# Second-layer tail: own rows added on the tensor engine, ELU read straight from PSUM, and one-hot scaling split between the vector and scalar engines

A Trainium2 kernel in raw Bass, reviewed for correctness before it was run.

## The reference

~~~python
import numpy as np
import jax
import jax.numpy as jnp
def _softmax(x, axis=-1):
    return jax.nn.softmax(x, axis=axis)
def _gelu(x):
    return jax.nn.gelu(x, approximate=True)
def _silu(x):
    return jax.nn.silu(x)
def _sigmoid(x):
    return jax.nn.sigmoid(x)
def _layernorm(x, axis=-1, eps=1e-05):
    m = jnp.mean(x, axis=axis, keepdims=True)
    v = jnp.var(x, axis=axis, keepdims=True)
    return (x - m) / jnp.sqrt(v + eps)
def _scatter_add(tgt, idx, src, axis=0):
    return tgt.at[idx].add(src)
def _segment_sum(src, seg, n):
    return jax.ops.segment_sum(src, seg, n)
kernel_name = 'mk_adj_preln_d2_adj_r2_2c888b'
def setup_inputs(seed: int=0):
    np.random.seed(seed)
    _w = jnp.asarray
    def _rec_inputs():
        import jax
        import jax.numpy as jnp
        _gk = jax.random.key(seed)
        x = -0.001003 + 1 * jax.random.normal(jax.random.fold_in(_gk, 1), (6144, 128), jnp.float32)
        _a = jax.random.bernoulli(jax.random.fold_in(_gk, 2), 0.000325521, (6144, 6144))
        adj = _a.astype(jnp.int32)
        return (x, adj)
    x, adj = _rec_inputs()
    def _L0_gnn_setup():
        import jax, jax.numpy as jnp
        import numpy as np
        M = 6144
        N = 6144
        D = 128
        TEMPERATURE = 0.07
        NEG_PAD = jnp.float32(-2 ** 32 + 1)
        key = jax.random.key(seed)
        k1, k2, k3, k4 = jax.random.split(key, 4)
        xx_anchor = jax.random.normal(k1, (M, D), dtype=jnp.float32)
        inp = jax.random.normal(k2, (N, D), dtype=jnp.float32)
        adj = (jax.random.uniform(k3, (M, N)) < 0.002).astype(jnp.int32)
        limit = jnp.sqrt(6.0 / (D + D)).astype(jnp.float32)
        weight = jax.random.uniform(k4, (D, D), minval=-limit, maxval=limit, dtype=jnp.float32)
        return {'xx_anchor': xx_anchor, 'input': inp, 'adj': adj, 'weight': weight}
    _L0_gnn_all = _L0_gnn_setup()
    _L0_gnn_in = {k: v for k, v in _L0_gnn_all.items() if k in ('input', 'weight')}
    del _L0_gnn_all
    def _L1_gnn_setup():
        import jax, jax.numpy as jnp
        import numpy as np
        N = 4096
        IN = 128
        OUT = 128
        THR = 0.0001
        ALPHA = 0.2
        NEG = -1000000000.0
        key = jax.random.key(seed)
        k1, k2, k3, k4 = jax.random.split(key, 4)
        inp = jax.random.normal(k1, (N, IN), jnp.float32)
        W = jax.random.normal(k2, (IN, OUT), jnp.float32) * (1.414 * np.sqrt(2.0 / (IN + OUT)))
        a = jax.random.normal(k3, (2 * OUT, 1), jnp.float32) * (1.414 * np.sqrt(2.0 / (2 * OUT + 1)))
        adj = jax.random.randint(k4, (N, N), 0, 2, jnp.int32)
        return {'input': inp, 'W': W, 'a': a, 'adj': adj, 'M': N}
    _L1_gnn_all = _L1_gnn_setup()
    _L1_gnn_in = {k: v for k, v in _L1_gnn_all.items() if k in ('W', 'a')}
    del _L1_gnn_all
    return {'x': x, 'adj': adj, 'L0_gnn_input': _L0_gnn_in['input'], 'L0_gnn_weight': _L0_gnn_in['weight'], 'L1_gnn_W': _L1_gnn_in['W'], 'L1_gnn_a': _L1_gnn_in['a']}
def reference(x, adj, L0_gnn_input, L0_gnn_weight, L1_gnn_W, L1_gnn_a):
    import jax
    import jax.numpy as jnp
    def _L0_gnn_ref(xx_anchor, input, adj, weight):
        import jax, jax.numpy as jnp
        import numpy as np
        M = 6144
        N = 6144
        D = 128
        TEMPERATURE = 0.07
        NEG_PAD = jnp.float32(-2 ** 32 + 1)
        anchor_adj = jnp.einsum('md,de,ne->mn', xx_anchor, weight, input)
        scores = jnp.where(adj > 0, anchor_adj, NEG_PAD)
        atten = jax.nn.softmax(scores / TEMPERATURE, axis=1)
        return atten @ input
    def _L1_gnn_ref(input, W, a, adj, M):
        import jax, jax.numpy as jnp
        import numpy as np
        N = 4096
        IN = 128
        OUT = 128
        THR = 0.0001
        ALPHA = 0.2
        NEG = -1000000000.0
        h = input @ W
        a_src = a[:OUT, 0]
        a_dst = a[OUT:, 0]
        e = jax.nn.leaky_relu((h[:M] @ a_src)[:, None] + (h @ a_dst)[None, :], negative_slope=ALPHA)
        valid = (adj[:M] > 0) & (h.sum(axis=1) != 0)[None, :]
        att = jax.nn.softmax(jnp.where(valid, e, NEG), axis=1)
        att = jnp.where(valid, att, 0.0)
        L = valid.sum(axis=1).astype(h.dtype)
        top = att.max(axis=1)
        attention = jnp.where(att >= THR, att, 0.0) * L[:, None]
        attention = jnp.where((top > THR)[:, None], attention, 0.0)
        h_prime = attention @ h
        return jax.nn.elu(h[:M] + h_prime)
    h = jnp.maximum(_layernorm(x, axis=-1), 0.0)
    x = x + _L0_gnn_ref(h, L0_gnn_input, adj, L0_gnn_weight)
    h = jnp.maximum(_layernorm(x, axis=-1), 0.0)
    x = x + _L1_gnn_ref(h, L1_gnn_W, L1_gnn_a, adj, 6144)
    return x
_drawn_inputs = setup_inputs
def setup_inputs(seed=0):
    import zlib
    import numpy as np
    out = dict(_drawn_inputs(seed))
    spreads = {}
    factors = {}
    for name, (base, spread) in spreads.items():
        noise = np.random.default_rng([zlib.crc32(name.encode()), seed]).standard_normal(out[name].shape)
        drawn = base * np.exp(spread * noise) if base else spread * noise
        out[name] = jnp.asarray(drawn.astype(out[name].dtype))
    for name, factor in factors.items():
        out[name] = (out[name] * factor).astype(out[name].dtype)
    return out
~~~

## The kernel before

This version passed the check below.

Parts that the change does not touch are left out, as marked.

~~~python
import concourse.bass as bass
from concourse import mybir
import itertools
from contextlib import ExitStack
F32 = mybir.dt.float32
BF16 = mybir.dt.bfloat16
I32 = mybir.dt.int32
U32 = mybir.dt.uint32
U8 = mybir.dt.uint8
F8 = mybir.dt.float8e4
ALU = mybir.AluOpType
ACT = mybir.ActivationFunctionType
AX = mybir.AxisListType.X
P = 128
EPS = 1e-5
TEMPERATURE = 0.07
NEG_PAD = float(-2 ** 32 + 1)
NEG = -1000000000.0
THR = 0.0001
ALPHA = 0.2
RSQRT_SEED = float(0x5F3759DF)
LIMIT = 0
# ... lines 23 to 44 left out
def dense_path(nc, x, adj, inp, w0, w1, a, out):
    N, D = x.shape
    T = N // P
    C = 512
    NC = N // C
    Q = C // P
# ... lines 51 to 54 left out
    with ExitStack() as ctx:
        def sb(name, shape, dt=F32):
            return ctx.enter_context(nc.sbuf_tensor("d_" + name, shape, dt))
        def sem(name):
            return ctx.enter_context(nc.semaphore("d_" + name))
# ... lines 60 to 94 left out
        def pb(name):
            return ctx.enter_context(nc.psum_tensor("d_" + name, [P, C], F32))
# ... lines 97 to 311 left out
        with nc.Block() as block:
# ... lines 313 to 340 left out
            def _(act):
                with act.Fori(0, T) as t:
# ... lines 343 to 348 left out
                    nc.scalar.copy(keys_t[:, bass.ds(t * P, P)], sm_ps[:, 0:P]).then_inc(parts_kept, 1)
                    nc.scalar.copy(src_all[:, bass.ds(t, 1)], sm_ps[:, 2 * P:2 * P + 1]).then_inc(parts_kept, 1)
                    act.wait_ge(parts_kept, 2 * t + 2)
        attention(1)
        stored = sem("stored")
        with nc.Block() as block:
            @block.sync
            def _(sp):
                sp.dma_start(out_v, x_all[:]).then_inc(stored, 16)
                sp.wait_ge(stored, 16)
def fast_path(nc, x, adj, inp, w0, w1, a, out, overflow):
    N, D = x.shape
    T = N // P
    B = 4
    SIZES = [B] * (T // B)
    PART = 16
    NB = len(SIZES)
    FROM = [sum(SIZES[:b]) for b in range(NB)]
    FOLD = 512
    BLOCKS = N // FOLD
    G = 3
    THIRD = N // G
    TB = THIRD // FOLD
    RING = 5
    QUARTERS = 4
    NKEY = QUARTERS * 8
    LEVELS = 3
    SLOTS = 16
    BG = B * G
    LW = 2 * SLOTS + 1
    LP = LW + 1
    FEW = 4
    REC = D + 3
    BIAS_E = 127
    FAR = 1e30
    KEY_BITS = 9
    SMALL = 448
    PIECES = 3
    RW = PIECES * SLOTS
    GAP = 512.0
    Q = 8
    NQ = T // Q
    QG = Q * G
    PK = 3 * PIECES + 1
    inp_v = inp.rearrange("(p t) d -> p t d", p=P)
    a_v = a.rearrange("(k d) o -> d (k o)", k=2)
    tables = [nc.dram_tensor(f"table{g}", [THIRD, REC], F32, kind="Internal").ap() for g in range(G)]
# ... lines 396 to 404 left out
    with ctx:
        def sb(name, shape, dt=F32):
            return ctx.enter_context(nc.sbuf_tensor(name, shape, dt))
        def sem(name):
            return ctx.enter_context(nc.semaphore(name))
        def bank(name):
            return ctx.enter_context(nc.psum_tensor(name, [P, 512], F32))
# ... lines 412 to 418 left out
        E = [E0[:]] + [arena[:, i * T * REC:(i + 1) * T * REC].rearrange("p (t c) -> p t c", c=REC) for i in range(2)]
# ... lines 420 to 451 left out
        X = sb("X", [P, 2, BG, D])
# ... lines 453 to 508 left out
        K = [bank("K0"), bank("K1")]
        SA, SB = bank("SA"), bank("SB")
# ... lines 511 to 522 left out
        ws_kept, mean_kept, inp_summed, empty_r, mean_added, RT_r = (sem(s) for s in (
            "ws_kept", "mean_kept", "inp_summed", "empty_r", "mean_added", "RT_r"))
        signed, folded, keys_used = sem("signed"), sem("folded"), sem("keys_used")
        deg_r, pref_r, R_r, lists_r, lists_kept = sem("deg_r"), sem("pref_r"), sem("R_r"), sem("lists_r"), sem("lists_kept")
        idx_r = sem("idx_r")
        X_r = [sem(f"X_r{b}") for b in range(NB)]
        spread_r, spread_used = sem("spread_r"), sem("spread_used")
        so_r, rows_r, centred, ex_r, p_r, pe_r, d_r, exp_e_r, RTp_r = (sem(s) for s in (
            "so_r", "rows_r", "centred", "ex_r", "p_r", "pe_r", "d_r", "exp_e_r", "RTp_r"))
        att_r, ln_r, ln_x_r = sem("att_r"), sem("ln_r"), sem("ln_x_r")
        hid_r, hid_turned, hid_kept, h_r, h_kept, rec_r = (sem(s) for s in (
            "hid_r", "hid_turned", "hid_kept", "h_r", "h_kept", "rec_r"))
        table_stored = [sem("table_stored0"), sem("table_stored1")]
        hx_r, hx_turned, hx_kept, g_made, g_high, g3_r = (sem(s) for s in (
            "hx_r", "hx_turned", "hx_kept", "g_made", "g_high", "g3_r"))
        over_r, over_sum = sem("over_r"), sem("over_sum")
        E_r = [[sem(f"E{g}_r{i}") for i in range(NQ)] for g in range(G)]
        h2_r = [sem("h2_r0"), sem("h2_r1")]
        take_r, rows2_r, cen2, ex2_r, pk_r, shares2_r, d2_r, exp2_e_r, RTp2_r, att2_r, z_r, e_r, out_r, out_stored = (
            sem(s) for s in ("take_r", "rows2_r", "cen2", "ex2_r", "pk_r", "shares2_r", "d2_r", "exp2_e_r", "RTp2_r",
                             "att2_r", "z_r", "e_r", "out_r", "out_stored"))
        def tiles(b):
            return bass.ds(FROM[b], SIZES[b])
        def edges(b):
            return bass.ds(FROM[b] * G, SIZES[b] * G)
        def wait(eng, s, value):
            if value > 0:
                eng.wait_ge(s, value)
        def x_of(b):
            return X_late if b == NB - 1 else X[:, b % 2]
        def att_of(b):
            return {NB - 2: K[1], NB - 1: K[0]}.get(b, W1)
        def small_of(b):
            return SA[:, SMALL:SMALL + 3 * SIZES[b]]
        def cols(bank_, b):
            return bank_[:, 0:SIZES[b] * D].rearrange("p (b m) -> p b m", m=D)
        def quads(bank_):
            return bank_[:].rearrange("p (b m) -> p b m", b=B)
        X_flat = X[:].rearrange("p q e d -> p (q e d)")
        def late(start):
            return X_flat[:, start:start + B * D].rearrange("p (b d) -> p b d", d=D)
        RTp2 = [RTp[:], X_flat[:, 0:BG * P].rearrange("p (e r) -> p e r", r=P)]
        z = [late(BG * P), late(BG * P + B * D)]
        zr = [late(BG * P + 2 * B * D), hid[:]]
        h2 = [hs[:, q, :, 0:D] for q in range(2)]
        sel = [b[:, 0:QG * RW].rearrange("p (t g c s) -> p t g c s", t=Q, g=G, c=PIECES) for b in (
            g3[:].rearrange("p c b d -> p (c b d)"), below[:].rearrange("p e r -> p (e r)"))]
        cand_w = cand[:].rearrange("p b l e -> p (b l e)")
        above_w = above[:].rearrange("p g b s -> p (g b s)")
        sm = code_f[:, 112:112 + B]
        sc2, vm2, ex2 = (cand_w[:, i * Q * SLOTS:(i + 1) * Q * SLOTS].rearrange("p (t s) -> p t s", s=SLOTS)
                         for i in range(3))
        pk, pk_w = (above_w[:, i * Q * 3:(i + 1) * Q * 3].rearrange("p (t k) -> p t k", k=3) for i in range(2))
        pk3 = above_w[:, 48:48 + Q * PK // 2].bitcast(BF16).rearrange("p (t k) -> p t k", k=PK)
        u_e = above_w[:, 96:96 + QG].rearrange("p (t g) -> p t g", g=G)
        x2_e, w_e = above_w[:, 120:120 + QG], above_w[:, 144:144 + QG]
        m3 = code_f[:, 0:3 * QG].rearrange("p (e k) -> p e k", k=3)
        nval, sm2 = code_f[:, 80:80 + Q], code_f[:, 96:96 + Q]
        RPARTS = [sum((SIZES[k] * G + 3) // 4 for k in range(b)) for b in range(NB + 1)]
        def parts_of(b):
            return RPARTS[b + 1] - RPARTS[b]
        S2 = [W0, W1]
        S3 = [SA, SB]
        att2 = [K[0], K[1], G0, G1]
        def halves(j):
            return [b for b in range(NB) if FROM[b] // B == j]
        def rows4(j):
            return bass.ds(j * B, B)
        def rows8(i):
            return bass.ds(i * Q, Q)
        def edges8(i):
            return bass.ds(i * QG, QG)
        with nc.Block() as block:
            @block.sync
            def _(sp):
# ... lines 598 to 600 left out
                for n in range(NB):
                    for u in range(SIZES[n]):
                        for third in range(G):
                            load = (FROM[n] + u) * G + third
                            wait(sp, signed, load - RING + 1)
                            sp.dma_start(ring[:, load % RING, :],
                                         rows_of(adj, n)[:, u, third * THIRD:(third + 1) * THIRD]
                                         ).then_inc(adj_loaded[load % RING], 16)
                            if load == RING - 1:
                                sp.dma_start(w_sb[:, 0, :], w0).then_inc(w_loaded, 16)
                                sp.dma_start(w_sb[:, 1, :], w1).then_inc(w_loaded, 16)
                                sp.dma_start(a_sb[:, 0:2], a_v, allow_slow_non_contiguous=True).then_inc(w_loaded, 16)
                                full = (NB - 2) * B
                                sp.dma_start(x_all[:, 0:full, :].rearrange("p (b j) d -> p b j d", j=B),
                                             x[0:full * P, :].rearrange("(b p j) d -> p b j d", p=P, j=B)
                                             ).then_inc(x_loaded, 16)
                                for b in (NB - 2, NB - 1):
                                    sp.dma_start(x_all[:, tiles(b), :], rows_of(x, b)).then_inc(x_loaded, 16)
                            if load == 2 * RING - 1:
                                sp.dma_start(inp_sb, inp_v).then_inc(inp_loaded, 16)
                    if n >= 4:
                        store(n - 4)
                for b in range(NB - 4, NB):
                    store(b)
                for q in range(2):
                    sp.wait_ge(table_stored[q], 16 * len(range(q, NB, 2)))
                def own(j):
                    for b in halves(j):
                        at = FROM[b] - j * B
                        sp.dma_start(hs[:, j % 2, at:at + SIZES[b], :], table_of(b)).then_inc(h2_r[j % 2], 16)
                own(0)
                own(1)
                for j in range(T // B):
                    if j + 2 < T // B:
                        sp.wait_ge(z_r, j + 1)
                        own(j + 2)
                    sp.wait_ge(out_r, j + 1)
                    for b in halves(j):
                        sp.dma_start(rows_of(out, b), x_all[:, tiles(b), :]).then_inc(out_stored, 16)
                sp.wait_ge(out_stored, 16 * NB)
            @block.gpsimd
            def _(pool):
                link = Chain(pool, pool_chain)
                pool.memset(half_c[:], -0.5)
                pool.memset(bits[:], 0.0)
                pool.memset(key_one[:], 0.0)
                link(pool.memset(key_add[:], 0.0))
                for b in range(BLOCKS):
                    last = pool.affine_select(out=bits[:, b, :], in_=bits[:, b, :], compare_op=ALU.not_equal,
                                       fill=float(FOLD // 2 << b), base=0, pattern=[[-1, P]], channel_multiplier=1)
                link(last)
                link(pool.memset(key_one[0:1, :], 1.0))
                link(pool.memset(key_one[32:33, :], 1.0))
                link(pool.memset(key_add[0:1, :], float(FOLD // 2 << BLOCKS)))
                pool.iota(key_add[32:33, :], pattern=[[1, FOLD]], base=-(FOLD // 2), channel_multiplier=0,
                          allow_small_or_imprecise_dtypes=True).then_inc(key_const, 1)
                pool.wait_ge(key_const, 1)
                pool.memset(ident[:], 0.0)
# ... lines 659 to 680 left out
                pool.iota(slot_of[:], pattern=[[0, BG], [-1, SLOTS]], base=0, channel_multiplier=1,
                          allow_small_or_imprecise_dtypes=True).then_inc(pool_const, 1)
                pool.wait_ge(pool_const, 1)
                link.reset()
                def neighbours(b, first, last):
                    pool.wait_ge(idx_r, b + 1)
                    if b < NB - 1:
                        wait(pool, att_r, b - 1)
                    for e in range(first, last):
                        at = FROM[b] * G + e
# ... lines 691 to 717 left out
                def third_stored(g):
                    for q in range(2):
                        pool.wait_ge(table_stored[q], 16 * len(range(q, last_of(g) + 1, 2)))
                EARLY = 8
                for n in range(1, NB):
# ... lines 723 to 752 left out
            def _(act):
                link = Chain(act, act_chain)
                act.wait_ge(key_const, 1)
                def convert(n, c):
                    load = FROM[n] * G + c
                    act.wait_ge(adj_loaded[load % RING], (load // RING + 1) * 16)
                    wait(act, folded, load - RING + 1)
                    nc.scalar.activation(sign[:, load % RING, :], ring[:, load % RING, :], ACT.Sign, bias=half_c[:],
                                         scale=1.0, saturate=False).then_inc(signed, 1)
                def hidden_x(b):
                    act.wait_ge(ln_x_r, (FROM[b] + SIZES[b] - 1) // PART + 1)
                    wait(act, hx_turned, b)
                    for t in range(SIZES[b]):
                        tile = FROM[b] + t
# ... lines 767 to 769 left out
                def keep_turned_x(b):
                    act.wait_ge(hx_turned, b + 1)
                    wait(act, g_made, b)
                    nc.scalar.copy(hx_t[:, 0:SIZES[b]], cols(W0, b)).then_inc(hx_kept, 1)
                def keep_high(b):
                    act.wait_ge(g_made, b + 1)
                    wait(act, spread_r, FROM[b])
                    nc.scalar.copy(g3[:, 0, 0:SIZES[b]], cols(W0, b)).then_inc(g_high, 1)
                def keep_R(b):
                    for i in range(0, SIZES[b] * G, 4):
                        width = min(4, SIZES[b] * G - i)
                        act.wait_ge(R_made, RPARTS[b] + i // 4 + 1)
                        nc.scalar.copy(R_all[:, bass.ds(FROM[b] * G + i, width), :],
                                       one_hot_bank(i // 4)[:, 0:width * P].rearrange("p (e r) -> p e r", r=P),
                                       saturate=False).then_inc(R_r, 1)
                def keep_RT(b):
                    for i in range(0, SIZES[b] * G, 4):
                        width = min(4, SIZES[b] * G - i)
                        act.wait_ge(RT_made, RPARTS[b] + i // 4 + 1)
                        nc.scalar.copy(RT_all[:, bass.ds(FROM[b] * G + i, width), :],
                                       one_hot_bank(parts_of(b) + i // 4)[:, 0:width * P].rearrange("p (e r) -> p e r", r=P),
                                       saturate=False).then_inc(RT_r, 1)
                def keep_h(b):
                    act.wait_ge(h_r, b + 1)
                    wait(act, table_stored[b % 2], 16 * (b // 2))
                    nc.scalar.copy(hs[:, b % 2, 0:SIZES[b], 0:D], cols(W1, b)).then_inc(h_kept, 1)
                def exponent(b):
                    act.wait_ge(centred, b + 1)
                    nc.scalar.activation(ex[:, 0:SIZES[b]], sc[:, 0:SIZES[b]], ACT.Exp, bias=zero_c[:],
                                         scale=1.0 / TEMPERATURE).then_inc(ex_r, 1)
                def exponent_of_edges(b):
                    act.wait_ge(d_r, b + 1)
                    nc.scalar.activation(x_e[:, 0:SIZES[b] * G], d_e[:, 0:SIZES[b] * G], ACT.Exp, bias=zero_c[:],
                                         scale=1.0 / TEMPERATURE).then_inc(exp_e_r, 1)
                def hidden(b):
                    act.wait_ge(ln_r, b + 1)
                    wait(act, hid_turned, b)
                    for t in range(SIZES[b]):
                        last = nc.scalar.activation(hid[:, t, :], x_all[:, FROM[b] + t, :], ACT.Relu,
                                                    bias=shift[:, t:t + 1], scale=rstd[:, t:t + 1])
                    last.then_inc(hid_r, 1)
                def keep_turned(b):
                    act.wait_ge(hid_turned, b + 1)
                    wait(act, h_r, b)
                    nc.scalar.copy(hid_t[:, 0:SIZES[b]], cols(W1, b)).then_inc(hid_kept, 1)
                for n in range(NB + 5):
# ... lines 816 to 836 left out
                        keep_high(b2)
                    more(6)
                    if 0 <= b1 < NB:
                        keep_R(b1)
                    more(1)
                    if 0 <= b1 < NB:
                        keep_RT(b1)
                        keep_turned_x(b1)
                    more(1)
                    if n == 0:
                        act.wait_ge(wt_r, 1)
                        nc.scalar.copy(w1_t[:], W0[:, 0:P]).then_inc(wt_kept, 1)
                        act.wait_ge(ws_r, 1)
                        nc.scalar.copy(w1_s[:], W0[:, P:P + 3]).then_inc(ws_kept, 1)
                    if n == 1:
                        act.wait_ge(mean_r, 1)
                        nc.scalar.mul(mean_b[:], W1[:, 0:D], 1.0 / N).then_inc(mean_kept, 1)
                def elu_parts(j):
                    act.wait_ge(z_r, j + 1)
                    link(nc.scalar.activation(zr[j % 2], z[j % 2], ACT.Relu, bias=zero_c[:], scale=-1.0))
                    nc.scalar.activation(zr[j % 2], zr[j % 2], ACT.Exp, bias=zero_c[:], scale=-1.0).then_inc(e_r, 1)
                def exponent2(i):
                    act.wait_ge(cen2, i + 1)
                    nc.scalar.activation(ex2, sc2, ACT.Exp, bias=zero_c[:], scale=1.0).then_inc(ex2_r, 1)
                def exponent2_of_edges(i):
                    act.wait_ge(d2_r, i + 1)
                    nc.scalar.activation(x2_e, u_e.rearrange("p t g -> p (t g)"), ACT.Exp, bias=zero_c[:],
                                         scale=1.0).then_inc(exp2_e_r, 1)
                for i in range(NQ + 2):
                    if 0 <= i - 1 < NQ:
                        exponent2_of_edges(i - 1)
                    if 0 <= i - 2:
                        elu_parts(2 * (i - 2))
                    if i < NQ:
                        exponent2(i)
                    if 0 <= i - 2:
                        elu_parts(2 * (i - 2) + 1)
            @block.vector
            def _(dve):
                nc.vector.memset(over_rest[:], 0.0)
                nc.vector.memset(over_key[:], 0.0)
                nc.vector.memset(over_list[:], 0.0)
                nc.vector.memset(over_end[:], 0.0)
                nc.vector.memset(mv[:], 1.0).then_inc(init_r, 1)
                dve.wait_ge(init_r, 1)
                tt, ts, stt = nc.vector.tensor_tensor, nc.vector.tensor_scalar, nc.vector.scalar_tensor_tensor
                copy = nc.vector.tensor_copy
                link = Chain(dve, chain)
                def find(b, u):
                    tile = FROM[b] + u
                    dve.wait_ge(folded, G * (tile + 1))
                    w = FOLD // QUARTERS
                    for q in range(QUARTERS):
                        last = nc.vector.max(keys[:, b % 2, u, q, :], K[tile % 2][:, q * w:(q + 1) * w])
                    last.then_inc(keys_used, 1)
                def decode(b):
# ... lines 893 to 935 left out
                def ends_of_rows(b):
# ... lines 937 to 939 left out
                    tt(below[:, 0:n_e], iota_b[:].unsqueeze(1).broadcast_to([P, n_e, P]),
                       SA[:, BG:BG + n_e].unsqueeze(2).broadcast_to([P, n_e, P]), ALU.is_lt).then_inc(below_r, 1)
                    tt(lists3[:, q, 0:size, :, 2 * SLOTS].rearrange("p b g -> p g b"),
                       SA[:, 0:n_e].rearrange("p (b g) -> p g b", g=G), cum[:, 1:G + 1, 0:size], ALU.subtract)
                    tt(over_end[:, 0:n_e], over_end[:, 0:n_e], SA[:, BG:BG + n_e], ALU.max).then_inc(lists3_r, 1)
                def columns_of_edges(b):
                    size = SIZES[b]
# ... lines 947 to 988 left out
                def pieces_of_scores(b):
# ... lines 990 to 996 left out
                    tt(pick3[:, 0:n_e], ohs_all[:, edges(b), :].unsqueeze(2).broadcast_to([P, n_e, PIECES, SLOTS]),
                       parts.unsqueeze(3).broadcast_to([P, n_e, PIECES, SLOTS]), ALU.mult).then_inc(so_r, 1)
                def split_g(b):
                    size = SIZES[b]
# ... lines 1001 to 1004 left out
                def centre(b):
# ... lines 1006 to 1010 left out
                    link(nc.vector.reduce_max(top, score_, AX))
                    tt(score_, score_, mi[:, 0:size, 0:1].broadcast_to([P, size, SLOTS]), ALU.subtract).then_inc(centred, 1)
                def normalise(b):
                    size = SIZES[b]
# ... lines 1015 to 1029 left out
                def shares(b):
                    n_e = SIZES[b] * G
                    dve.wait_ge(exp_e_r, b + 1)
                    link(tt(p_e[:, 0:n_e], x_e[:, 0:n_e], mie[:, 0:n_e, 1], ALU.mult))
                    wait(dve, att_r, b)
                    tt(RTp[:, 0:n_e], RT_all[:, edges(b), :], p_e[:, 0:n_e].unsqueeze(2).broadcast_to([P, n_e, P]), ALU.mult
                       ).then_inc(RTp_r, 1)
# ... lines 1037 to 1042 left out
                def norms_of_x(k):
# ... lines 1044 to 1052 left out
                    rsqrt_of(rstd_x[:, part], var_x[:], half_x[:], newton_x[:])
                    stt(shift_x[:, part], mv_x[:, :, 0], -1.0, rstd_x[:, part], ALU.mult, ALU.mult).then_inc(ln_x_r, 1)
                def add_attention(b):
                    dve.wait_ge(mean_added, b + 1)
# ... lines 1057 to 1064 left out
                def norms(b):
                    ts(var[:], mv[:, :, 1], EPS, None, ALU.add)
                    link(ts(half_var[:], mv[:, :, 1], EPS, -0.5, ALU.add, ALU.mult))
                    wait(dve, hid_r, b)
                    rsqrt_of(rstd[:], var[:], half_var[:], newton[:])
                    stt(shift[:], mv[:, :, 0], -1.0, rstd[:], ALU.mult, ALU.mult).then_inc(ln_r, 1)
                for n in range(NB + 5):
                    b1, b2, b3, b4 = n - 1, n - 2, n - 3, n - 4
# ... lines 1073 to 1132 left out
                def take(i):
                    for g in range(G):
                        dve.wait_ge(E_r[g][i], Q * 16)
                        pieces = E[g][:, rows8(i), D:D + 2].bitcast(BF16)[:, :, 0:PIECES]
                        last = tt(sel[i % 2][:, :, g], ohs_all[:, edges8(i), :].rearrange("p (t g) s -> p t g s", g=G)[:, :, g, :]
                                  .unsqueeze(2).broadcast_to([P, Q, PIECES, SLOTS]),
                                  pieces.unsqueeze(3).broadcast_to([P, Q, PIECES, SLOTS]), ALU.mult)
                    last.then_inc(take_r, 1)
                    dve.wait_ge(take_r, i + 1)
                def centre2(i):
                    dve.wait_ge(rows2_r, i + 1)
                    link(nc.vector.reduce_sum(sc2, S2[i % 2][:, 0:Q * RW].rearrange("p (t c s) -> p t s c", t=Q, c=PIECES), AX))
                    link(tt(sc2, sc2, src_all[:, rows8(i)].unsqueeze(2).broadcast_to([P, Q, SLOTS]), ALU.add))
# ... lines 1146 to 1149 left out
                    link(nc.vector.reduce_max(pk[:, :, 1], sc2, AX))
                    tt(sc2, sc2, pk[:, :, 1:2].broadcast_to([P, Q, SLOTS]), ALU.subtract).then_inc(cen2, 1)
                    nc.vector.reduce_sum(nval, vm2, AX)
                def norm2(i):
                    dve.wait_ge(ex2_r, i + 1)
                    link(nc.vector.reduce_sum(sm2, ex2, AX))
                    link(nc.vector.reciprocal(pk[:, :, 2], sm2))
# ... lines 1157 to 1159 left out
                    link(tt(pk_w, pk, pieces[:, :, 0, :], ALU.subtract))
                    link(copy(pieces[:, :, 1, :], pk_w))
                    tt(pieces[:, :, 2, :], pk_w, pieces[:, :, 1, :], ALU.subtract).then_inc(pk_r, 1)
                def spread_shares(i):
                    return S3[i % 2][:, 0:QG * PK].rearrange("p (e k) -> p e k", k=PK)
                def differences2(i):
                    dve.wait_ge(shares2_r, i + 1)
                    link(nc.vector.reduce_sum(
                        m3, spread_shares(i)[:, :, 0:3 * PIECES].rearrange("p e (c k) -> p e k c", k=3), AX))
                    m = m3.rearrange("p (t g) k -> p t g k", g=G)
                    for g in range(G):
                        last = tt(u_e[:, :, g], E[g][:, rows8(i), D + 2], m[:, :, g, 0], ALU.add)
                    link(last)
                    link(stt(u_e, u_e, ALPHA, u_e, ALU.mult, ALU.max))
                    link(tt(u_e, u_e, m[:, :, :, 1], ALU.subtract))
                    ts(u_e, u_e, 0.0, None, ALU.min).then_inc(d2_r, 1)
                def weights2(i):
                    dve.wait_ge(exp2_e_r, i + 1)
                    link(tt(w_e, x2_e, m3[:, :, 2], ALU.mult))
                    link(stt(w_e, w_e, THR, w_e, ALU.is_ge, ALU.mult))
                    link(tt(w_e, w_e, spread_shares(i)[:, :, PK - 1], ALU.mult))
                def shares2(j):
                    wait(dve, att2_r, j - 1)
                    e = bass.ds(j * BG, BG)
                    w = w_e[:, (j % 2) * BG:(j % 2 + 1) * BG]
                    tt(RTp2[j % 2], RT_all[:, e, :], w.unsqueeze(2).broadcast_to([P, BG, P]), ALU.mult).then_inc(RTp2_r, 1)
                def add_own(j):
                    dve.wait_ge(att2_r, j + 1)
                    dve.wait_ge(h2_r[j % 2], 16 * sum(len(halves(k)) for k in range(j % 2, j + 1, 2)))
                    tt(z[j % 2], quads(att2[j % 4]), h2[j % 2], ALU.add).then_inc(z_r, 1)
                def result(j):
                    dve.wait_ge(z_r, j + 1)
                    link(stt(x_all[:, rows4(j), :], z[j % 2], 0.0, x_all[:, rows4(j), :], ALU.max, ALU.add))
                    dve.wait_ge(e_r, j + 1)
                    stt(x_all[:, rows4(j), :], zr[j % 2], -1.0, x_all[:, rows4(j), :], ALU.add, ALU.add).then_inc(out_r, 1)
                for i in range(NQ + 2):
                    e1, e2 = 0 <= i - 1 < NQ, 0 <= i - 2
                    if i < NQ:
                        take(i)
                    if e1:
                        differences2(i - 1)
                    if e2:
                        add_own(2 * (i - 2))
                    if i < NQ:
                        centre2(i)
                    if e1:
                        weights2(i - 1)
                        shares2(2 * (i - 1))
                    if e2:
                        add_own(2 * (i - 2) + 1)
                        result(2 * (i - 2))
                    if i < NQ:
                        norm2(i)
                    if e1:
                        shares2(2 * (i - 1) + 1)
                    if e2:
                        result(2 * (i - 2) + 1)
                link.step()
                link.reset()
            @block.tensor
            def _(pe):
                mm, tr = nc.tensor.matmul, nc.tensor.transpose
                pe.wait_ge(key_const, 1)
                def fold(n, c):
                    tile, third = FROM[n] + c // G, c % G
                    load = tile * G + third
                    if third == 0:
                        wait(pe, keys_used, tile - 1)
                    pe.wait_ge(signed, load + 1)
                    bank_ = K[tile % 2]
# ... lines 1230 to 1235 left out
                def spread(b, t):
                    pe.wait_ge(g3_r, b + 1)
                    pe.wait_ge(R_r, RPARTS[b + 1])
                    pe.wait_ge(RT_r, RPARTS[b + 1])
                    wait(pe, spread_used, FROM[b] + t // 3)
                    for g in range(G):
                        for c in range(PIECES):
# ... lines 1243 to 1245 left out
                def first_edges(b):
                    pe.wait_ge(deg_r, b + 1)
                    wait(pe, lists_kept, b)
                    wait(pe, rec_r, b - 2)
                    n_e = SIZES[b] * G
                    rhs = deg[:, 0:SIZES[b]].rearrange("p b g -> p (b g)")
                    mm(SA[:, 0:n_e], tri_lt[:], rhs, start=True, stop=True)
                    mm(SA[:, BG:BG + n_e], tri_le[:], rhs, start=True, stop=True).then_inc(pref_r, 1)
                def make_R(b):
                    pe.wait_ge(below_r, b + 1)
                    wait(pe, spread_used, FROM[b])
                    for i in range(0, SIZES[b] * G, 4):
                        width = min(4, SIZES[b] * G - i)
                        if i // 4 >= 2:
                            pe.wait_ge(R_r, RPARTS[b] + i // 4 - 1)
                        mm(one_hot_bank(i // 4)[:, 0:width * P], step_of[:],
                           below[:, i:i + width].rearrange("p e r -> p (e r)"), start=True, stop=True).then_inc(R_made, 1)
                def make_RT(b):
                    n = parts_of(b)
# ... lines 1265 to 1301 left out
                def attend(b):
                    pe.wait_ge(RTp_r, b + 1)
                    if att_of(b) is W1:
                        wait(pe, h_kept, b)
                    for t in range(SIZES[b]):
                        for g in range(G):
# ... lines 1308 to 1311 left out
                def turn_hx(b):
                    pe.wait_ge(hx_r, b + 1)
                    wait(pe, g3_r, b)
                    wait(pe, spread_used, FROM[b])
                    for t in range(SIZES[b]):
                        last = tr(W0[:, t * P:(t + 1) * P], hx[:, t, :], ident[:])
# ... lines 1318 to 1323 left out
                def turn_hid(b):
                    pe.wait_ge(hid_r, b + 1)
                    wait(pe, h_kept, b)
                    for t in range(SIZES[b]):
                        last = tr(W1[:, t * P:(t + 1) * P], hid[:, t, :], ident[:])
                    last.then_inc(hid_turned, 1)
                def project_hid(b):
                    pe.wait_ge(hid_kept, b + 1)
                    pe.wait_ge(lists_kept, min(b + 3, NB))
                    wait(pe, rec_r, b)
                    for t in range(SIZES[b]):
                        mm(W1[:, t * D:(t + 1) * D], hid_t[:, t, :], w_sb[:, 1, :], start=True, stop=True)
                        last = mm(small_of(b)[:, 3 * t:3 * t + 3], hid_t[:, t, :], w1_s[:], start=True, stop=True)
                    last.then_inc(h_r, 1)
                for n in range(NB + 5):
# ... lines 1339 to 1378 left out
                    if n == 0:
                        pe.wait_ge(pool_const, 1)
                        pe.wait_ge(w_loaded, 48)
                        tr(W0[:, 0:P], w_sb[:, 1, :], ident[:]).then_inc(wt_r, 1)
                        pe.wait_ge(wt_kept, 1)
                        mm(W0[:, P:P + 3], w1_t[:], a_sb[:], start=True, stop=True).then_inc(ws_r, 1)
                        pe.wait_ge(ws_kept, 1)
                    if n == 1:
                        pe.wait_ge(inp_summed, 1)
                        mm(W1[:, 0:D], ones[:], inp_sum[:], start=True, stop=True).then_inc(mean_r, 1)
                pe.wait_ge(over_r, 1)
                mm(SB[0:1, 511:512], over1[:], ones[:, 0:1], start=True, stop=True).then_inc(over_sum, 1)
                def rows2(i):
                    pe.wait_ge(take_r, i + 1)
                    wait(pe, cen2, i - 1)
                    for t in range(Q):
                        for g in range(G):
                            last = mm(S2[i % 2][:, t * RW:(t + 1) * RW], RT_all[:, (i * Q + t) * G + g, :],
                                      sel[i % 2][:, t, g].rearrange("p c s -> p (c s)"), start=(g == 0), stop=(g == G - 1))
                    last.then_inc(rows2_r, 1)
                def edge_shares2(i):
                    pe.wait_ge(pk_r, i + 1)
                    for t in range(Q):
                        for g in range(G):
                            e = t * G + g
                            last = mm(S3[i % 2][:, e * PK:(e + 1) * PK], R_all[:, i * QG + e, :], pk3[:, t, :],
                                      start=True, stop=True)
                    last.then_inc(shares2_r, 1)
                def attend2(j):
                    pe.wait_ge(RTp2_r, j + 1)
                    wait(pe, z_r, j - 3)
                    for t in range(B):
                        for g in range(G):
                            last = mm(att2[j % 4][:, t * D:(t + 1) * D], RTp2[j % 2][:, t * G + g, :],
                                      E[g][:, j * B + t, 0:D], start=(g == 0), stop=(g == G - 1))
                    last.then_inc(att2_r, 1)
                for i in range(NQ + 2):
                    if 0 <= i - 1 < NQ:
                        edge_shares2(i - 1)
                    if 0 <= i - 2:
                        attend2(2 * (i - 2) + 1)
                    if i < NQ:
                        rows2(i)
                    if 0 <= i - 1 < NQ:
                        attend2(2 * (i - 1))
def build(nc, *args):
    with nc.sbuf_tensor("overflow", [P, 1], I32) as overflow:
        fast_path(nc, *args, overflow)
        overflowed = nc.values_load(overflow[0:1, 0:1], min_val=0, max_val=4 * P)
        with nc.If(overflowed > LIMIT):
            dense_path(nc, *args)
        nc.end_ifs()
INPUTS = ["x", "adj", "L0_gnn_input", "L0_gnn_weight", "L1_gnn_W", "L1_gnn_a"]
def kernel(**inputs):
# ... lines 1433 to 1437 left out
    for name in INPUTS:
        array = np.ascontiguousarray(inputs[name])
        arrays["in_" + name] = array
        args.append(nc.dram_tensor("in_" + name, array.shape, mybir.dt.from_np(array.dtype), kind="ExternalInput").ap())
    out = nc.dram_tensor("out_x", arrays["in_x"].shape, F32, kind="ExternalOutput").ap()
# ... lines 1443 to 1446 left out
~~~

## The change

The second attention layer's tail is rebalanced to take work off the vector engine. The row's own `h` is accumulated into the attention bank by an identity matmul, so the `z` buffers and `add_own` go away, and both ELU halves read the bank directly. The scaling of the one-hot matrices is split: the first eight of twelve edges stay on the vector engine and the scalar engine does the other four with a per-partition scale. The edge weights get two buffers, and two new semaphores carry the hand-offs.

~~~diff
--- before.py
+++ after.py
@@ -537,11 +537,11 @@
             "hx_r", "hx_turned", "hx_kept", "g_made", "g_high", "g3_r"))
         over_r, over_sum = sem("over_r"), sem("over_sum")
         E_r = [[sem(f"E{g}_r{i}") for i in range(NQ)] for g in range(G)]
         h2_r = [sem("h2_r0"), sem("h2_r1")]
-        take_r, rows2_r, cen2, ex2_r, pk_r, shares2_r, d2_r, exp2_e_r, RTp2_r, att2_r, z_r, e_r, out_r, out_stored = (
+        take_r, rows2_r, cen2, ex2_r, pk_r, shares2_r, d2_r, exp2_e_r, RTp2_r, att2_r, w2_r, RTp2_rest_r, e_r, out_r, out_stored = (
             sem(s) for s in ("take_r", "rows2_r", "cen2", "ex2_r", "pk_r", "shares2_r", "d2_r", "exp2_e_r", "RTp2_r",
-                             "att2_r", "z_r", "e_r", "out_r", "out_stored"))
+                             "att2_r", "w2_r", "RTp2_rest_r", "e_r", "out_r", "out_stored"))
         def tiles(b):
             return bass.ds(FROM[b], SIZES[b])
         def edges(b):
             return bass.ds(FROM[b] * G, SIZES[b] * G)
@@ -561,10 +561,9 @@
         X_flat = X[:].rearrange("p q e d -> p (q e d)")
         def late(start):
             return X_flat[:, start:start + B * D].rearrange("p (b d) -> p b d", d=D)
         RTp2 = [RTp[:], X_flat[:, 0:BG * P].rearrange("p (e r) -> p e r", r=P)]
-        z = [late(BG * P), late(BG * P + B * D)]
-        zr = [late(BG * P + 2 * B * D), hid[:]]
+        zr = [late(BG * P), hid[:]]
         h2 = [hs[:, q, :, 0:D] for q in range(2)]
         sel = [b[:, 0:QG * RW].rearrange("p (t g c s) -> p t g c s", t=Q, g=G, c=PIECES) for b in (
             g3[:].rearrange("p c b d -> p (c b d)"), below[:].rearrange("p e r -> p (e r)"))]
         cand_w = cand[:].rearrange("p b l e -> p (b l e)")
@@ -574,9 +573,11 @@
                          for i in range(3))
         pk, pk_w = (above_w[:, i * Q * 3:(i + 1) * Q * 3].rearrange("p (t k) -> p t k", k=3) for i in range(2))
         pk3 = above_w[:, 48:48 + Q * PK // 2].bitcast(BF16).rearrange("p (t k) -> p t k", k=PK)
         u_e = above_w[:, 96:96 + QG].rearrange("p (t g) -> p t g", g=G)
-        x2_e, w_e = above_w[:, 120:120 + QG], above_w[:, 144:144 + QG]
+        x2_e = above_w[:, 120:120 + QG]
+        w_e = [above_w[:, 144:144 + QG], above_w[:, 168:168 + QG]]
+        ON_DVE = 8
         m3 = code_f[:, 0:3 * QG].rearrange("p (e k) -> p e k", k=3)
         nval, sm2 = code_f[:, 80:80 + Q], code_f[:, 96:96 + Q]
         RPARTS = [sum((SIZES[k] * G + 3) // 4 for k in range(b)) for b in range(NB + 1)]
         def parts_of(b):
@@ -631,9 +632,9 @@
                 own(0)
                 own(1)
                 for j in range(T // B):
                     if j + 2 < T // B:
-                        sp.wait_ge(z_r, j + 1)
+                        sp.wait_ge(att2_r, j + 1)
                         own(j + 2)
                     sp.wait_ge(out_r, j + 1)
                     for b in halves(j):
                         sp.dma_start(rows_of(out, b), x_all[:, tiles(b), :]).then_inc(out_stored, 16)
@@ -851,27 +852,40 @@
                     if n == 1:
                         act.wait_ge(mean_r, 1)
                         nc.scalar.mul(mean_b[:], W1[:, 0:D], 1.0 / N).then_inc(mean_kept, 1)
                 def elu_parts(j):
-                    act.wait_ge(z_r, j + 1)
-                    link(nc.scalar.activation(zr[j % 2], z[j % 2], ACT.Relu, bias=zero_c[:], scale=-1.0))
+                    act.wait_ge(att2_r, j + 1)
+                    link(nc.scalar.activation(zr[j % 2], quads(att2[j % 4]), ACT.Relu, bias=zero_c[:], scale=-1.0))
                     nc.scalar.activation(zr[j % 2], zr[j % 2], ACT.Exp, bias=zero_c[:], scale=-1.0).then_inc(e_r, 1)
                 def exponent2(i):
                     act.wait_ge(cen2, i + 1)
                     nc.scalar.activation(ex2, sc2, ACT.Exp, bias=zero_c[:], scale=1.0).then_inc(ex2_r, 1)
                 def exponent2_of_edges(i):
                     act.wait_ge(d2_r, i + 1)
                     nc.scalar.activation(x2_e, u_e.rearrange("p t g -> p (t g)"), ACT.Exp, bias=zero_c[:],
                                          scale=1.0).then_inc(exp2_e_r, 1)
+                def shares2_rest(j):
+                    act.wait_ge(w2_r, j // 2 + 1)
+                    wait(act, att2_r, j - 1)
+                    for e in range(ON_DVE, BG):
+                        at = (j % 2) * BG + e
+                        last = nc.scalar.activation(RTp2[j % 2][:, e, :], RT_all[:, j * BG + e, :], ACT.Copy, bias=0.0,
+                                                    scale=w_e[j // 2 % 2][:, at:at + 1])
+                    last.then_inc(RTp2_rest_r, 1)
                 for i in range(NQ + 2):
-                    if 0 <= i - 1 < NQ:
+                    e1 = 0 <= i - 1 < NQ
+                    if e1:
                         exponent2_of_edges(i - 1)
                     if 0 <= i - 2:
                         elu_parts(2 * (i - 2))
+                    if e1:
+                        shares2_rest(2 * (i - 1))
                     if i < NQ:
                         exponent2(i)
                     if 0 <= i - 2:
                         elu_parts(2 * (i - 2) + 1)
+                    if e1:
+                        shares2_rest(2 * (i - 1) + 1)
             @block.vector
             def _(dve):
                 nc.vector.memset(over_rest[:], 0.0)
                 nc.vector.memset(over_key[:], 0.0)
@@ -1174,40 +1188,37 @@
                     link(tt(u_e, u_e, m[:, :, :, 1], ALU.subtract))
                     ts(u_e, u_e, 0.0, None, ALU.min).then_inc(d2_r, 1)
                 def weights2(i):
                     dve.wait_ge(exp2_e_r, i + 1)
-                    link(tt(w_e, x2_e, m3[:, :, 2], ALU.mult))
-                    link(stt(w_e, w_e, THR, w_e, ALU.is_ge, ALU.mult))
-                    link(tt(w_e, w_e, spread_shares(i)[:, :, PK - 1], ALU.mult))
+                    wait(dve, RTp2_rest_r, 2 * i - 2)
+                    w = w_e[i % 2]
+                    link(tt(w, x2_e, m3[:, :, 2], ALU.mult))
+                    link(stt(w, w, THR, w, ALU.is_ge, ALU.mult))
+                    tt(w, w, spread_shares(i)[:, :, PK - 1], ALU.mult).then_inc(w2_r, 1)
+                    dve.wait_ge(w2_r, i + 1)
                 def shares2(j):
                     wait(dve, att2_r, j - 1)
-                    e = bass.ds(j * BG, BG)
-                    w = w_e[:, (j % 2) * BG:(j % 2 + 1) * BG]
-                    tt(RTp2[j % 2], RT_all[:, e, :], w.unsqueeze(2).broadcast_to([P, BG, P]), ALU.mult).then_inc(RTp2_r, 1)
-                def add_own(j):
+                    e = bass.ds(j * BG, ON_DVE)
+                    w = w_e[j // 2 % 2][:, (j % 2) * BG:(j % 2) * BG + ON_DVE]
+                    tt(RTp2[j % 2][:, 0:ON_DVE], RT_all[:, e, :], w.unsqueeze(2).broadcast_to([P, ON_DVE, P]), ALU.mult
+                       ).then_inc(RTp2_r, 1)
+                def result(j):
                     dve.wait_ge(att2_r, j + 1)
-                    dve.wait_ge(h2_r[j % 2], 16 * sum(len(halves(k)) for k in range(j % 2, j + 1, 2)))
-                    tt(z[j % 2], quads(att2[j % 4]), h2[j % 2], ALU.add).then_inc(z_r, 1)
-                def result(j):
-                    dve.wait_ge(z_r, j + 1)
-                    link(stt(x_all[:, rows4(j), :], z[j % 2], 0.0, x_all[:, rows4(j), :], ALU.max, ALU.add))
+                    link(stt(x_all[:, rows4(j), :], quads(att2[j % 4]), 0.0, x_all[:, rows4(j), :], ALU.max, ALU.add))
                     dve.wait_ge(e_r, j + 1)
                     stt(x_all[:, rows4(j), :], zr[j % 2], -1.0, x_all[:, rows4(j), :], ALU.add, ALU.add).then_inc(out_r, 1)
                 for i in range(NQ + 2):
                     e1, e2 = 0 <= i - 1 < NQ, 0 <= i - 2
                     if i < NQ:
                         take(i)
                     if e1:
                         differences2(i - 1)
-                    if e2:
-                        add_own(2 * (i - 2))
                     if i < NQ:
                         centre2(i)
                     if e1:
                         weights2(i - 1)
                         shares2(2 * (i - 1))
                     if e2:
-                        add_own(2 * (i - 2) + 1)
                         result(2 * (i - 2))
                     if i < NQ:
                         norm2(i)
                     if e1:
@@ -1405,13 +1416,16 @@
                                       start=True, stop=True)
                     last.then_inc(shares2_r, 1)
                 def attend2(j):
                     pe.wait_ge(RTp2_r, j + 1)
-                    wait(pe, z_r, j - 3)
+                    pe.wait_ge(RTp2_rest_r, j + 1)
+                    pe.wait_ge(h2_r[j % 2], 16 * sum(len(halves(k)) for k in range(j % 2, j + 1, 2)))
+                    wait(pe, out_r, j - 3)
                     for t in range(B):
                         for g in range(G):
-                            last = mm(att2[j % 4][:, t * D:(t + 1) * D], RTp2[j % 2][:, t * G + g, :],
-                                      E[g][:, j * B + t, 0:D], start=(g == 0), stop=(g == G - 1))
+                            mm(att2[j % 4][:, t * D:(t + 1) * D], RTp2[j % 2][:, t * G + g, :],
+                               E[g][:, j * B + t, 0:D], start=(g == 0), stop=False)
+                        last = mm(att2[j % 4][:, t * D:(t + 1) * D], ident[:], h2[j % 2][:, t, :], start=False, stop=True)
                     last.then_inc(att2_r, 1)
                 for i in range(NQ + 2):
                     if 0 <= i - 1 < NQ:
                         edge_shares2(i - 1)
~~~

## The check

The check is the build for the chip, then a run in the instruction-level simulator with its race detector on. The run must end, and the outputs must be finite and agree with the reference within bounds. The ways it can end:

A. it passes
B. a data race: two accesses to the same memory (SBUF, PSUM or DRAM) that nothing orders, a PSUM bank conflict among them
C. a semaphore race: a wait that different increments can meet, or an increment or clear that is not ordered with a wait and can change what the wait sees
D. deadlock or hang: instructions wait on each other for ever, whether the build finds the cycle, the simulator stops, or the run times out
E. NaN or inf turns up in an output or on the way
F. wrong values: finite, but they differ from the reference by more than the check allows
G. a read of memory that was never written or still holds another tile's data, or an access out of bounds
H. the build refuses the kernel: no space, an operand or instruction that the hardware rules do not allow, or a check of the builder such as low-precision accumulation
I. the chip stops the program with an error

## The review, before the run

Sizes: T=48, B=4, G=3, BG=12, Q=8, NQ=6. So j runs over 0..11 and the tail loops over i=0..7.

**`zr` reuse (least trusted).** ACT writes `zr[j % 2]` in `elu_parts(j)`. DVE reads it in the second `stt` of `result(j)`. So `elu_parts(j)` must follow `result(j-2)`.
- The old wait, `act.wait_ge(z_r, j + 1)`, gave this order, because `add_own(j)` came after `result(j-2)` in DVE order. The new wait is `act.wait_ge(att2_r, j + 1)`.
- `attend2(j)` waits for `out_r` at j-3, which is `result(j-4)`, and for `RTp2_r` at j+1. `shares2(2(i-1))` stands before `result(2(i-2))` in the DVE loop, so `RTp2_r` does not cover `result(j-2)`.
- For j ≤ 9 another path saves it. ACT first runs `exponent2_of_edges`, whose `d2_r` wait is met only after the previous DVE trip has ended.
- In the last trip, i=7, `e1` is false and that wait is gone. `elu_parts(10)` needs `result(8)`, which is in DVE trip 6.
- The edges into `elu_parts(10)` are: `w2_r`≥6 and `RTp2_r`≥11, both before `result(8)`; `out_r`≥7; and `h2_r` through SP, which had passed `out_r`≥8, that is `result(7)`. None reaches `result(8)`.
- Likewise `elu_parts(11)` against `result(9)`: `RTp2_r`≥12 comes from `shares2(11)`, just before `result(9)`. PE waits `out_r`≥8, and SP's `own(11)` follows only `out_r`≥9.
- Both are write-after-read pairs on `zr[0]` and `zr[1]` with nothing between them. Simulated timing probably keeps them apart, so values would stay right, but a detector that follows ordering reports them.

**`att2` banks, two readers.** ACT's Relu and DVE's first `stt` both read `quads(att2[j % 4])` after the same `att2_r`≥j+1, with no order between them. The Trainium skill's "PSUM — Partial Sum Buffer" says two engines on one bank and quadrant collide, reads against reads included. At j=10 and 11 both engines may be waiting on the same increment. Previously DVE alone read the bank.

**`att2` reuse by PE.** `wait(pe, out_r, j - 3)` covers `result(j-4)`, which itself waited `e_r`. Both readers are therefore done. Safe.

**`RTp2`.** DVE writes edges 0:8 and ACT writes 8:12, so they are disjoint. Both wait `att2_r`≥j-1, and PE waits both semaphores. Safe.

**`w_e`.** There are two buffers. `weights2(i)` waits `RTp2_rest_r`≥2i-2, which covers `shares2_rest(2i-3)`. The DVE readers are in order, and `w2_r` is waited on by DVE and ACT. `above_w` has 3·4·16=192 columns if shaped as its names say, and 168:192 just fits. `pk3` ends at 88. Safe.

**`hs`.** PE waits 16·(j//2+1) on `h2_r[j % 2]`. `own(j+2)` waits `att2_r`≥j+1, so one DMA per semaphore is in flight and PE has finished reading. Safe.

**Deadlock.** `attend2(j)` now depends on `own(j)`, and so on SP having passed `out_r`≥j-2. That is `result(j-3)`, always in an earlier DVE trip. `norm2(i)` needs `exponent2(i)`, which sits behind `shares2_rest(2(i-1))`, and its `w2_r` is raised earlier in the same DVE trip. No cycle through i=7.

**PSUM groups.** Each t has its start at g=0 and its stop on the identity matmul. Groups in one bank follow one another, so clearing the written-bits harms no open group. Safe.

**Shapes and numerics.** `zr[0]` moves to X_flat 1536:2048, clear of `RTp2[1]` at 0:1536. The identity product preserves the sum apart from rounding. The `stt` has one PSUM input. `ACT.Copy` with a `[P,1]` scale and `bias=0.0` is the only new instruction form, a small build risk.

A 22, B 68, C 2, D 2, E 1, F 1, G 1, H 3, I 0 (percent).

Forecast: B

## The result

The version failed with a data race.

~~~text
PsumBankConflict: PSUM bank conflict (core 0): DVE READ(K0) and the earlier Activation READ(K0) both use PSUM bank 0, partitions 0-31, and nothing orders them: the earlier instruction is Activation instruction #400 and engine DVE is only synchronized with Activation instructions through #399. Two engines may not access one 2048-byte PSUM bank within the same 32-partition quadrant at the same time, reads included and whether or not their bytes overlap (here partitions 0-127 on Activation and 0-127 on DVE): the bank is one single-ported RAM per partition and the hardware does not arbitrate. On trn2 the NEFF runs to completion and NRT reports TRAINIUM_NC_ERROR_TYPE_PSUM_COLLISION (NRT_EXEC_COMPLETED_WITH_ERR, code 1004), a colliding read can return corrupted data and a colliding Activation or DVE write is mostly dropped; measured for every pairing of a PE write, an Activation read or write and a DVE read or write in one block, clean across quadrants and across banks. Order the two with a semaphore wait, or put them on different banks. (neuron-cc's scheduler fences such pairs, in a pass concourse does not run; Tile serializes the accesses to each PSUM bank.)
Prior Instruction I-2564 : ACT Activation wait:S[att2_r]>=1 out=[dt.float32@X_set+1536:[[3072, 128], [1, 512]]] in=[dt.float32@K0_set:[[512, 128], [1, 512]], dt.float32@zero_c_set:[[1, 128], [1, 1]], -1, 0] func=ActivationFunctionType.Relu  update:S[act_chain]++1
Current Instruction I-5578 : DVE TensorScalarPtr wait:S[att2_r]>=1 out=[dt.float32@x_all_set:[[6144, 128], [1, 512]]] in=[dt.float32@K0_set:[[512, 128], [1, 512]], 0, dt.float32@x_all_set:[[6144, 128], [1, 512]]] op0=AluOpType.max reverse0=False op1=AluOpType.add reverse1=False apply_transpose=False is_tensor_scalar_addr=False is_scalar_tensor_tensor=True is_tensor_tensor_scan=False negate_second_output=False  update:S[chain]++1
~~~

## Why

**The two instructions.** Both printed instructions carry `wait:S[att2_r]>=1` and read K0, so both belong to j=0.
- The Activation instruction is the Relu of `elu_parts(0)`. It reads K0, which is `att2[0]`, and writes `X_set+1536`. That is `zr[0]`, since `late(BG * P)` starts at 12·128 = 1536.
- The DVE instruction is the first `stt` of `result(0)`. It reads K0 and writes `x_all` from offset 0.

**The cause.** The change makes both engines read the bank directly:
- ACT: `link(nc.scalar.activation(zr[j % 2], quads(att2[j % 4]), ACT.Relu, bias=zero_c[:], scale=-1.0))`
- DVE: `link(stt(x_all[:, rows4(j), :], quads(att2[j % 4]), 0.0, x_all[:, rows4(j), :], ALU.max, ALU.add))`

Each is preceded by its own wait for `att2_r` at j+1. That orders both after PE's matmuls but not against each other. The wait that would order them, `dve.wait_ge(e_r, j + 1)`, stands after the first `stt`, so it covers the read of `zr` but not that read of the bank.

Before the change, only `add_own` read the bank in this tail. ACT and DVE then shared `z`, which lay in SBUF, where two reads need no order. Moving the shared operand to PSUM made read against read a conflict.

**The numbers in the message.** ACT trip i=2 runs `exponent2_of_edges(1)` and then the Relu of `elu_parts(0)`. DVE trip i=2 reaches `result(0)` after `weights2(1)`, which waits `exp2_e_r` at 2. That increment comes from `exponent2_of_edges(1)`, the ACT instruction just before the Relu. This matches "only synchronized with Activation instructions through #399" with the Relu as #400. The same pattern recurs for every j, on banks K0, K1, G0 and G1 in turn.

**Smallest repair (not run).** Move the existing wait above the first `stt`:

~~~python
def result(j):
    dve.wait_ge(att2_r, j + 1)
    dve.wait_ge(e_r, j + 1)
    link(stt(...))
    stt(...).then_inc(out_r, 1)
~~~

`e_r` is raised by the Exp, which `link` places after the Relu, so the Relu has finished reading the bank when DVE starts. This is a real ordering and does not merely silence the check. It adds no cycle, because `elu_parts(j)` does not depend on `result(j)` and `result(j)` already had to pass this wait. The cost is that the first `stt` can no longer overlap the two activations of `elu_parts(j)`. PE's reuse of the bank is already covered by `wait(pe, out_r, j - 3)`.

**What stays open.** The output shows one report. By reading, a second hazard remains that this repair does not touch. `elu_parts(10)` may rewrite `zr[0]` without being ordered after `result(8)` reads it, and `elu_parts(11)` likewise for `zr[1]` and `result(9)`. A `wait(act, out_r, j - 1)` at the head of `elu_parts` would close both (not run). No run shows whether the detector would report them, or whether the rest of the changed code passes.

The weight buffers, the split of `RTp2` and the identity matmul take no part in the reported conflict.

## On a chip

It can do harm when the two reads overlap in time. The Trainium skill's "PSUM — Partial Sum Buffer" reports that a ScalarE read and a VectorE read of one bank and quadrant raise `PSUM_COLLISION` (status 1004) and that colliding reads mostly return wrong data. Whether these two reads overlap on a given run depends on timing that nothing shown measures.

## The review in hindsight

The letter was right and the reported pair was named: "ACT's Relu and DVE's first `stt` both read `quads(att2[j % 4])` after the same `att2_r`≥j+1, with no order between them." Citing the rule that reads collide with reads settled that this is a fault and not a harmless shared read.

The ranking was off. The review headed the `zr` write-after-read as "least trusted", and it is a narrower hazard found only in the last trip. The bank conflict holds for every j and was bound to come up first in the tail. The sentence "At j=10 and 11 both engines may be waiting on the same increment" looked for trips where the engines meet in time, but the detector asks only for an order.

Counting trip i=2 would have shown this. The last ACT instruction that DVE has waited for before `result(0)` is `exponent2_of_edges(1)`, one short of the Relu. The review relied on the `e_r` wait for PE's reuse of the bank but did not remark that `dve.wait_ge(e_r, j + 1)` stands one statement too low for this pair.

The `zr` claim itself is neither confirmed nor refuted by the run.

## What to carry to other kernels

When a change removes an SBUF staging copy and lets two engines read a PSUM bank directly, order the two reads. In SBUF a ScalarE reader and a VectorE reader need no order, but in PSUM ScalarE and VectorE on one bank and quadrant at the same time collide even when both only read. Two waits on the same producer semaphore order each reader after the producer and not against the other. Check also where an existing wait between the two engines stands, since it protects only the instructions after it.
